# A change to a kernel

A Trainium2 kernel in raw Bass. Each change is traced through the code before it is run; then its result is given, and at the end why.

## The inputs

From the reference program:

~~~python
kernel_name = 'mk_audio_tower_d1_tok_audfeat768_r4_c40f69'
~~~

The reference program's inputs, by name, type and shape:

~~~text
x: float32 [64, 256, 192]
L0_tok_Wq: float32 [8, 16]
L0_tok_bq: float32 [8]
L0_tok_Wkv: float32 [16, 16]
L0_tok_bkv: float32 [8]
L0_attn_Wq: float32 [192, 768]
L0_attn_Wk: float32 [192, 192]
L0_attn_Wv: float32 [192, 192]
L0_attn_Wo: float32 [768, 192]
L0_ffn_in_weight: float32 [768, 192]
L0_ffn_in_bias: float32 [768]
L0_ffn_out_weight: float32 [768, 192]
~~~

## The kernel

This version passes the check below. Parts that the changes do not touch are left out, as marked.

~~~python
from contextlib import ExitStack
import numpy as np
import concourse.bass as bass
from concourse import mybir
ALU = mybir.AluOpType
ACT = mybir.ActivationFunctionType
F32 = mybir.dt.float32
F32R = mybir.dt.float32r
BF16 = mybir.dt.bfloat16
AX_X = mybir.AxisListType.X
P = 128
D = 192
D2 = D - P
DP = 2 * P
T = 16
T2 = T // 2
NH, NKV, HD = 12, 3, 64
REP = NH // NKV
DQ, DKV = NH * HD, NKV * HD
NW = DQ + 2 * P + DKV
V_COLS = slice(NW - DP, NW)
V_OF = DP - DKV
PROJ = (3, 0, 1, 2)
HID = 768
NM = HID // P
# ... lines 26 to 32 left out
GROUPS = (1, 0, 2)
B32 = 32
NB = P // B32
PIECES = ((0, 8), (8, 4))
# ... lines 37 to 40 left out
def const_tables():
# ... lines 42 to 46 left out
    blk = (token[:, None] // T2 == row[None, :] // T2)
# ... lines 48 to 57 left out
def program(nc, x, w_tok, b_tok, bq_row, w_att1, w_att2, wo, w_in1, w_in2, b_in, w_out,
# ... lines 59 to 61 left out
    with ExitStack() as ctx:
        def sb(name, shape, dt=F32):
            return ctx.enter_context(nc.sbuf_tensor(name, shape, dt))
        def sem(name):
            return ctx.enter_context(nc.semaphore(name))
        RING = [ctx.enter_context(nc.psum_tensor(f"ring{a}", [P, 1536], F32)) for a in range(2)]
        B6 = ctx.enter_context(nc.psum_tensor("bank6", [P, 512], F32))
        B7 = ctx.enter_context(nc.psum_tensor("bank7", [P, 512], F32))
        TOK_QK, TOK_REST = RING[1][:, 0:512], RING[1][:, 512:512 + DP]
# ... lines 71 to 82 stand in the diff
        bias_sc = sb("bias_sc", [P, 1])
        w_raw1, w_raw2 = sb("w_raw1", [P, NW]), sb("w_raw2", [P, NW])
        WH1, WL1, W2S = (sb(n, [P, NW], F32R) for n in ("WH1", "WL1", "W2S"))
        wo_sb = sb("wo_sb", [P, NM, D])
        win_raw = sb("win_raw", [P, 2 * HID])
        FH1, FL1, F2S = (sb(n, [P, HID], F32R) for n in ("FH1", "FL1", "F2S"))
        b_hid, wout_sb = sb("b_hid", [P, NM]), sb("wout_sb", [P, NM, D])
        x_sb = sb("x_sb", [P, 2, 2, D])
        x2_sb = sb("x2_sb", [P, 2, 2 * D2])
        qkT1, qT2, kT2 = sb("qkT1", [P, 2, DP]), sb("qT2", [P, 2, P]), sb("kT2", [P, P])
        t_q = sb("t_q", [P, 2, D])
        t_s, t_e, t_a, t_aT = (sb(n, [P, 2, P]) for n in ("t_s", "t_e", "t_a", "t_aT"))
        t_neg, t_sum, t_rs = (sb(n, [P, 2]) for n in ("t_neg", "t_sum", "t_rs"))
        t_v, h_next = sb("t_v", [P, 2, D]), sb("h_next", [P, 2, D])
        h_cur, h_wait = [sb("h_cur0", [P, D]), sb("h_cur1", [P, D])], sb("h_wait", [P, D])
        st1, mv1, ve1, rs1 = sb("st1", [P, 2, 6]), sb("mv1", [P, 2, 2]), sb("ve1", [P, 2]), sb("rs1", [P, 2])
        xn = sb("xn", [P, 2, DP])
        XH, XL = sb("XH", [P, 2, 2, P], F32R), sb("XL", [P, 2, 2, P], F32R)
        rot_c, rot_s, qkT = (sb(n, [P, 4, 2, 2, P]) for n in ("rot_c", "rot_s", "qkT"))
        m_neg, e_sum, e_rcp = (sb(n, [P, 2, NH]) for n in ("m_neg", "e_sum", "e_rcp"))
        E, EB, ET = (sb(n, [P, 2, NH * P]) for n in ("E", "EB", "ET"))
        v_tok, v_late, OT = sb("v_tok", [P, 2, DKV]), sb("v_late", [P, DKV]), sb("OT", [P, 2, DQ])
        h2, h2_kept = sb("h2", [P, 2, D]), sb("h2_kept", [P, 2, D])
        st2, mv2, ve2, rs2 = sb("st2", [P, 2, 6]), sb("mv2", [P, 2, 2]), sb("ve2", [P, 2]), sb("rs2", [P, 2])
        hn, off2 = sb("hn", [P, 2, DP]), sb("off2", [P, 1])
        HH, HL = sb("HH", [P, 2, 2, P], F32R), sb("HL", [P, 2, 2, P], F32R)
        G, out_sb = sb("G", [P, NM, 2 * P]), sb("out_sb", [P, 2, D])
# ... lines 110 to 116 stand in the diff
        vq_mm = sem("vq_mm")
        tqk_out, s_masked, s_max = (sem(n) for n in ("tqk_out", "s_masked", "s_max"))
        t_exp, t_rcp, t_norm = sem("t_exp"), sem("t_rcp"), sem("t_norm")
        aT_out, vq_out, h_out = sem("aT_out"), sem("vq_out"), sem("h_out")
        ln1_st, ln1_mv, ln1_ve, ln1_rs, xn_out = (
            sem(n) for n in ("ln1_st", "ln1_mv", "ln1_ve", "ln1_rs", "xn_out"))
        h_kept = [sem("h_kept0"), sem("h_kept1")]
        h_moved = sem("h_moved")
        xT_mm, XH_out, XL_out = sem("xT_mm"), sem("XH_out"), sem("XL_out")
        qk_mm, v_mm = sem("qk_mm"), sem("v_mm")
        rot_out, sin_out, q_out = sem("rot_out"), sem("sin_out"), sem("q_out")
        v_out, v_kept = sem("v_out"), sem("v_kept")
        sc_mm, low_mm, max_out, exp_out = sem("sc_mm"), sem("low_mm"), sem("max_out"), sem("exp_out")
# ... lines 130 to 136 stand in the diff
            sem(n) for n in ("ln2_st", "ln2_mv", "ln2_ve", "ln2_rs", "ln2_off"))
        hn_out = [sem("hn_out0"), sem("hn_out1")]
        hT_mm, HH_out, HL_out = sem("hT_mm"), sem("HH_out"), sem("HL_out")
        hid_mm = sem("hid_mm")
        gelu_out = sem("gelu_out")
        ffn_mm, res_out, stored = sem("ffn_mm"), sem("res_out"), sem("stored")
# ... lines 143 to 145 left out
        def need(eng, s, value):
            if not isinstance(value, int) or value > 0:
                eng.wait_ge(s, value)
        def wait_apart(eng, passed, *waits):
            for s, v in waits:
                need(eng, s, v)
            eng.sem_inc(passed, 1)
        def run(eng, step):
# ... lines 154 to 157 left out
                step(p, True, True, True, True)
            step(NP - 1, True, False, True, True)
            step(NP, False, False, True, True)
# ... lines 161 to 169 stand in the diff
                    sp.dma_start(x_sb[:, :, a, :], rows).then_inc(x_loaded, 16)
                    sp.dma_start(x2_sb[:, :, a * D2:(a + 1) * D2], rows[:, :, P:D]).then_inc(x_loaded, 16)
            def blocks_moved(a, q):
                for k, (s0, heads) in enumerate(PIECES):
                    c = slice(s0 * P, (s0 + heads) * P)
                    sp.wait_ge(blocks_out, 6 * q + 3 * a + 2 + k)
                    need(sp, filled[k], 64 * (2 * (q - 1) + a + 1))
                    sp.dma_start(spill[a, :, c], EB[:, a, c]).then_inc(spilled[k], 16)
                for k, (s0, heads) in enumerate(PIECES):
                    c = slice(s0 * P, (s0 + heads) * P)
                    need(sp, pv_mm, 4 * (q - 1) + 2 * a + k + 1)
                    sp.wait_ge(spilled[k], 16 * (2 * q + a + 1))
                    for j in range(NB):
                        sp.dma_start(ET[j * B32:(j + 1) * B32, a, c].rearrange("r (i e) -> r i e", i=NB),
                                     spill[a, :, c].rearrange("(i r) (j e) -> j r i e", i=NB, j=NB)[j]
                                     ).then_inc(filled[k], 16)
            def load_ahead(n):
                sp.wait_ge(s_mm, n)
                load(n)
            def store(n):
                sp.wait_ge(res_out, n + 1)
                for k in range(2):
                    sp.dma_start(out[bass.ds(2 * n, 2), k * D2:(k + 1) * D2].rearrange("a r d -> r a d"),
                                 out_sb[(1 - k) * D2:(2 - k) * D2]).then_inc(stored, 16)
            def step(p, att, ffn, fin, more):
                if ffn:
# ... lines 196 to 202 stand in the diff
            load(0)
            for dst, src in ((smask, c_mask), (ident, c_ident), (rope_kc, c_rope_kc), (rope_ks, c_rope_ks),
                             (rope_qc, c_rope_qc), (rope_qs, c_rope_qs)):
                sp.dma_start(dst[:], src).then_inc(s_const, 16)
# ... lines 207 to 209 left out
            with sp.Fori(2, NP - 2) as p:
                step(p, True, True, True, True)
            step(NP - 2, True, True, True, False)
            step(NP - 1, True, True, True, False)
            step(NP, False, True, True, False)
            step(NP + 1, False, False, True, False)
# ... lines 216 to 221 stand in the diff
            for dst, src in ((win_raw[:, 0:HID], w_in1), (win_raw[:, HID:2 * HID], w_in2), (b_hid[:], b_in),
# ... lines 223 to 233 stand in the diff
                    for s in range(REP * g, REP * (g + 1)):
                        last = nc.scalar.activation(E[:, a, s * P:(s + 1) * P], RING[a][:, s * P:(s + 1) * P], ACT.Exp,
                                                    bias=m_neg[:, a, s:s + 1], accum_out=e_sum[:, a, s:s + 1])
                    last.then_inc(exp_out, 1)
                def heads_out(q):
                    for b, c in enumerate((slice(0, 512), slice(512, DQ))):
                        heads = (c.stop - c.start) // P
                        act.wait_ge(pv_mm, 4 * q + b + 1)
                        nc.scalar.copy(OT[:, 0, c].rearrange("p (h i c) -> p h i c", h=heads, i=NB),
                                       RING[0][:, c].rearrange("p (i h c) -> p h i c", h=heads, i=NB)).then_inc(OT_out, 1)
                def tok_vq(i):
                    act.wait_ge(vq_mm, 2 * n + i + 1)
                    for k, (dst, bias) in enumerate(((t_v, bias_rows[:, 1:2]), (t_q, bias_sc[:]))):
                        r0 = (i ^ k) * (P // 2)
# ... lines 248 to 254 stand in the diff
                    act.wait_ge(ln2_off, p)
                    need(act, hT_mm, p - 1)
                    nc.scalar.activation(hn[:, 0, 0:D], h2[:, 0, :], ACT.Identity, scale=rs2[:, 0:1], bias=off2[:])
                    nc.scalar.activation(hn[:, 0, D:DP], h2[:, 0, P:D], ACT.Identity, scale=rs2[:, 0:1],
                                         bias=off2[:]).then_inc(hn_out[0], 1)
                if att:
                    act.wait_ge(h_out, p + 1)
                    need(act, h2_out, 2 * p - 1)
                    nc.scalar.copy(h_cur[0][:], h_next[:, 0, :]).then_inc(h_kept[0], 1)
                    nc.scalar.copy(h_wait[:], h_next[:, 1, :]).then_inc(h_moved, 1)
                if tok:
                    if isinstance(p, int) and p == -1:
# ... lines 267 to 284 stand in the diff
                    act.wait_ge(h_moved, p + 1)
                    need(act, h2_out, 2 * p)
                    nc.scalar.copy(h_cur[1][:], h_wait[:]).then_inc(h_kept[1], 1)
# ... lines 288 to 294 stand in the diff
                if tok:
                    act.wait_ge(xT_mm, n + 1)
                    nc.scalar.copy(XH[:].rearrange("p c a t -> p (c a t)"), B7[:]).then_inc(XH_out, 1)
                    if isinstance(p, int) and p == -1:
# ... lines 299 to 304 stand in the diff
                    for m in GELU_ORDER:
                        act.wait_ge(hid_mm, 3 * (p - 1) + m // 2 + 1)
                        nc.scalar.activation(G[:, m, :], HIDDEN[m // 2][:, (m % 2) * DP:(m % 2 + 1) * DP], ACT.Gelu,
                                             bias=b_hid[:, m:m + 1]).then_inc(gelu_out, 1)
            run(act, step)
        @block.gpsimd
        def _(pool):
# ... lines 312 to 317 stand in the diff
                    wait_apart(pool, pool_passed, (ln2_mv, done))
                    nc.gpsimd.tensor_scalar(ve2[:, a:a + 1], mv2[:, a, 1:2], EPS, None, ALU.add).then_inc(ln2_ve, 1)
                    pool.wait_ge(ln2_ve, done)
                    nc.gpsimd.tensor_tensor(rs2[:, a:a + 1], ve2[:, a:a + 1], half_neg[:, 0:1],
# ... lines 322 to 326 left out
                def rotated(a, i, done):
# ... lines 328 to 332 left out
                    nc.gpsimd.tensor_tensor(qkT[:, b, :, a], rot_c[:, b, :, a], rot_s[:, b, :, a],
                                            ALU.add).then_inc(q_out, 1)
                def probs(a, k, q):
                    g = GROUPS[k]
                    pool.wait_ge(rcp_out, 6 * q + 3 * a + k + 1)
                    e = E[:, a, 512 * g:512 * (g + 1)].rearrange("p (h k) -> p h k", h=REP)
                    r = e_rcp[:, a, REP * g:REP * (g + 1)].rearrange("p (h o) -> p h o", o=1).broadcast_to([P, REP, P])
                    nc.gpsimd.tensor_tensor(e, e, r, ALU.mult).then_inc(prob_out, 1)
                if ffn:
                    rstd2(2 * p - 1, 0)
                if att:
                    need(pool, sc_mm, 6 * p)
                    for i in range(4):
# ... lines 346 to 357 stand in the diff
                    pool.wait_ge(ln1_ve, n + 1)
                    nc.gpsimd.tensor_tensor(rs1[:], ve1[:], half_neg[:], ALU.pow).then_inc(ln1_rs, 1)
# ... lines 360 to 365 stand in the diff
            for a in range(2):
                nc.vector.memset(qT2[(1 - a) * D2:(2 - a) * D2, a, :], 0.0).then_inc(s_padded, 1)
            dve.wait_ge(s_w1, 16 * 4)
            nc.vector.tensor_scalar(wrep[:, 0, :], wrep[:, 0, :], TOK_SCALE, None, ALU.mult).then_inc(s_scaled, 1)
            nc.vector.tensor_scalar(bias_sc[:], bias_rows[:, 0:1], TOK_SCALE, None, ALU.mult).then_inc(s_scaled, 1)
            nc.vector.tensor_scalar(bqk_row[:, 0:P], bqk_row[:, 0:P], TOK_SCALE, None, ALU.mult).then_inc(s_scaled, 1)
            nc.vector.memset(bqk_row[:, P:DP], 0.0).then_inc(s_scaled, 1)
            dve.wait_ge(s_scaled, 4)
            blk_v = blk[:].rearrange("p (b s) -> p b s", s=T2)
            for j, dst in ((0, bd_qk[:, 0:P // 2]), (1, bd_qk[:, P // 2:P]),
                           (2, bd_vqv[:, 0]), (0, bd_vqv[:, 1]), (2, bd_vqv[:, 2])):
# ... lines 377 to 391 stand in the diff
                nc.vector.bn_aggr(mv[:, a, :], st[:, a, :]).then_inc(s_mv, 1)
            def normalise(src, mean_var, rs, dst, a):
                nc.vector.tensor_scalar(dst[:, a, 0:D], src[:, a, :], mean_var[:, a, 0:1], rs[:, a:a + 1],
                                        ALU.subtract, ALU.mult)
                return nc.vector.tensor_scalar(dst[:, a, D:DP], src[:, a, P:D], mean_var[:, a, 0:1], rs[:, a:a + 1],
# ... lines 397 to 402 stand in the diff
                        need(dve, q_out, 8 * p)
                    dve.wait_ge(qk_mm, 4 * p + i + 1)
                    src = RING[0][:, 512 * (i % 2):512 * (i % 2 + 1)]
                    cos = (rope_kc if b == 3 else rope_qc)[:].rearrange("p (o t) -> p o t", o=1).broadcast_to([P, 4, P])
                    nc.vector.tensor_tensor(rot_c[:, b].rearrange("p c a t -> p (c a) t"),
                                            src.rearrange("p (x t) -> p x t", t=P), cos, ALU.mult)
                    nc.vector.stream_shuffle(rot_s[:, b].rearrange("p c a t -> p (c a t)"), src, SWAP).then_inc(rot_out, 1)
# ... lines 410 to 414 left out
                def key_max(a, which):
                    for k in which:
                        g = GROUPS[k]
                        dve.wait_ge(sc_mm, 6 * p + 3 * a + k + 1)
                        nc.vector.tensor_reduce(
                            m_neg[:, a, REP * g:REP * (g + 1)],
                            RING[a][:, 512 * g:512 * (g + 1)].rearrange("p (h k) -> p h k", k=P),
                            AX_X, ALU.max, negate=True).then_inc(max_out, 1)
                def blocks_turned(a, k, q):
                    g = GROUPS[k]
# ... lines 425 to 433 stand in the diff
                        E[:, a, 512 * g:512 * (g + 1)].rearrange("p (h j r) -> p h j r", h=REP, j=NB)
                    ).then_inc(blocks_out, 1)
                def sums_inverted(a, k, q):
                    g = GROUPS[k]
# ... lines 438 to 446 stand in the diff
                def heads_out(q):
                    for b, c in enumerate((slice(0, 512), slice(512, DQ))):
                        heads = (c.stop - c.start) // P
                        dve.wait_ge(pv_mm, 4 * q + 2 + b + 1)
                        nc.vector.tensor_copy(OT[:, 1, c].rearrange("p (h i c) -> p h i c", h=heads, i=NB),
                                              RING[1][:, c].rearrange("p (i h c) -> p h i c", h=heads, i=NB)
                                              ).then_inc(OT1_out, 1)
                def attention_added(a, done):
# ... lines 455 to 461 stand in the diff
                def ffn_result():
                    dve.wait_ge(ffn_mm, 2 * (p - 1))
                    need(dve, stored, 32 * (p - 2))
# ... lines 465 to 470 stand in the diff
                    rotate(2)
                    rotate(3)
                if tok:
                    dve.wait_ge(qkT_mm, n + 1)
                    if isinstance(p, int) and p == -1:
# ... lines 476 to 484 left out
                if tok:
                    if isinstance(p, int) and p == -1:
                        dve.wait_ge(s_const, 16 * 6)
                    dve.wait_ge(s_mm, n + 1)
                    nc.vector.tensor_tensor(t_s[:], TOK_S.rearrange("p (a c) -> p a c", a=2),
                                            smask[:].rearrange("p (o c) -> p o c", o=1).broadcast_to([P, 2, P]),
# ... lines 491 to 498 stand in the diff
                    dve.wait_ge(t_exp, 2 * n + 2)
                    nc.vector.reciprocal(t_rs[:], t_sum[:]).then_inc(t_rcp, 1)
                    dve.wait_ge(t_rcp, n + 1)
# ... lines 502 to 507 stand in the diff
                    heads_out(p - 1)
# ... lines 509 to 541 stand in the diff
                                            HH[:].rearrange("p c a t -> p (c a t)").bitcast(F32),
                                            ALU.subtract).then_inc(HL_out, 1)
                if fin:
# ... lines 545 to 575 stand in the diff
                    need(dve, h2_copied, p)
                    attention_added(0, 2 * p + 1)
# ... lines 578 to 580 left out
        def _(pe):
            def group(out_ap, terms):
                for i, (lhsT, rhs) in enumerate(terms):
                    last = nc.tensor.matmul(out_ap, lhsT, rhs, start=(i == 0), stop=(i == len(terms) - 1))
                return last
            def step(p, att, tok, ffn, fin):
                n = p + 1
                first = {-1: "tok", 0: "att", 1: "ffn"}.get(p) if isinstance(p, int) else None
                def qk_projected(i):
                    b = PROJ[i]
                    if i == 0:
                        pe.wait_ge(XH_out, p + 1)
# ... lines 593 to 595 left out
                    for half in range(2):
                        c = slice((2 * b + half) * P, (2 * b + half + 1) * P)
                        for k, (w, r) in enumerate(((WH1, xh[0]), (WL1, xh[0]), (W2S, xh[1]), (WH1, xl[0]), (W2S, xl[1]))):
                            if i == 0 and half == 0 and k == 3:
                                pe.wait_ge(XL_out, p + 1)
                            last = nc.tensor.matmul(RING[0][:, 512 * (i % 2) + half * DP:512 * (i % 2) + (half + 1) * DP],
                                                    w[:, c], r, start=(k == 0), stop=(k == 4))
                    last.then_inc(qk_mm, 1)
                def v_projected():
                    if fin:
                        pe.wait_ge(gelu_out, 6 * (p - 2) + 4)
                    for a in range(2):
                        last = group(V_MM[:, a], [(t[:, k, a], w[:, V_COLS]) for t, k, w in
                                                  ((XH, 0, WH1), (XH, 0, WL1), (XH, 1, W2S), (XL, 0, WH1), (XL, 1, W2S))])
                    last.then_inc(v_mm, 1)
                def ffn_second(a, q, ms=range(NM)):
                    for m in ms:
                        if m == 0:
                            pe.wait_ge(gelu_out, 6 * q + 6)
                        last = nc.tensor.matmul(B6[:, a * D:(a + 1) * D], G[:, m, a * P:(a + 1) * P], wout_sb[:, m, :],
                                                start=(m == 0), stop=(m == NM - 1))
                    if NM - 1 in ms:
                        last.then_inc(ffn_mm, 1)
                def scores(a):
# ... lines 620 to 624 left out
                    for h in SCORE_ORDER:
# ... lines 626 to 631 left out
                        last = nc.tensor.matmul(RING[a][:, s * P:(s + 1) * P], qkT[rows, t // 2, t % 2, a],
                                                qkT[rows, 3, h // 8, a], start=True, stop=True)
                        if h in BANK_ENDS:
                            last.then_inc(sc_mm, 1)
                        if h == 9:
                            last.then_inc(low_mm, 1)
                def probs_v(a, q):
                    if tok and a == 0:
                        pe.wait_ge(h_out, n + 1)
                    if tok and a == 1:
                        pe.wait_ge(s_masked, n + 1)
                    elif fin and a == 1:
# ... lines 644 to 646 left out
                    v = v_tok[:, 0] if a == 0 else v_late[:]
                    first_8 = ET[:, a, 0:8 * P].rearrange("p (i h c) -> p i h c", i=NB, h=8)
# ... lines 649 to 663 stand in the diff
                        if j == 1:
                            need(pe, res_out, p - 1)
                        if j == 2 and att:
                            pe.wait_ge(exp_out, 6 * p + 3 + GROUPS.index(1) + 1)
# ... lines 668 to 675 left out
                        for m in (2 * j, 2 * j + 1):
                            for w, h in ((FH1, h1l), (F2S, h2l)):
                                last = nc.tensor.matmul(bank[:, (m % 2) * DP:(m % 2 + 1) * DP], w[:, m * P:(m + 1) * P], h,
                                                        start=False, stop=(m % 2 == 1 and w is F2S))
                        last.then_inc(hid_mm, 1)
                qk_columns = (slice(1, 3), slice(0, 4, 3))
                def tok_qk():
# ... lines 683 to 687 left out
                    for i in range(2):
                        dst = TOK_REST.rearrange("p (b c) -> p b c", b=4)[:, qk_columns[i]]
                        nc.tensor.matmul(dst, x2_sb[:, i], bd_qk[:], start=True, stop=True)
                    for i in range(2):
                        for a in range(2):
                            dst = TOK_QK[:, a * DP:(a + 1) * DP].rearrange("p (b c) -> p b c", b=4)[:, qk_columns[i]]
                            last = nc.tensor.matmul(dst, x_sb[:, i, a, 0:P], bd_qk[:], start=True, stop=True)
                    last.then_inc(qkT_mm, 1)
# ... lines 696 to 700 left out
                def tok_scores():
                    if isinstance(p, int) and p == -1:
                        pe.wait_ge(s_padded, 2)
# ... lines 704 to 707 left out
                    last.then_inc(s_mm, 1)
                def tok_probs_turned():
# ... lines 710 to 712 left out
                    for a in range(2):
                        last = nc.tensor.transpose(TOK_AT[:, a * P:(a + 1) * P], t_a[:, a, :], ident[:])
                    last.then_inc(aT_mm, 1)
                def tok_h():
# ... lines 717 to 719 left out
                    for a in range(2):
                        last = nc.tensor.matmul(TOK_H[:, a * D:(a + 1) * D], t_aT[:, a, :], t_v[:, a, :],
                                                start=True, stop=True)
                    last.then_inc(h_mm, 1)
                def x_turned():
                    for a in range(2):
                        pe.wait_ge(xn_out, 2 * n + a + 1)
                        for c in range(2):
                            last = nc.tensor.transpose(B7[:, (2 * c + a) * P:(2 * c + a + 1) * P],
                                                       xn[:, a, c * P:(c + 1) * P], ident[:])
                    last.then_inc(xT_mm, 1)
                def hn_turned():
# ... lines 732 to 735 left out
                    else:
                        pe.wait_ge(XL_out, NP)
                    for c in range(2):
                        for a in range(2):
                            last = nc.tensor.transpose(B7[:, (2 * c + a) * P:(2 * c + a + 1) * P],
                                                       hn[:, a, c * P:(c + 1) * P], ident[:])
                    last.then_inc(hT_mm, 1)
# ... lines 743 to 764 stand in the diff
                if tok:
                    tok_qk()
                if att:
                    qk_projected(2)
                    qk_projected(3)
                if tok:
                    tok_vq()
                if att:
# ... lines 773 to 775 left out
                if tok:
                    tok_scores()
                if att:
# ... lines 779 to 784 stand in the diff
                    ffn_second(0, p - 2, range(2, 4))
                if ffn:
# ... lines 787 to 792 stand in the diff
                if att:
                    scores(1)
                if ffn:
                    hn_turned()
                if fin:
# ... lines 798 to 803 stand in the diff
                    x_turned()
                if att:
                    output(0, p)
            run(pe, step)
def laid_out(x, tok_Wq, tok_bq, tok_Wkv, tok_bkv, Wq, Wk, Wv, Wo, in_weight, in_bias, out_weight):
# ... lines 809 to 813 left out
    return {
        "x": x,
        "w_tok": np.tile(np.concatenate([tok_Wq.T, tok_Wkv.T], axis=1), (P // T, 1)),
        "b_tok": np.tile(np.stack([tok_bq, tok_bkv], axis=1), (P // T2, 1)),
        "bq_row": np.tile(tok_bq[None, :], (P, P // T2)),
# ... lines 819 to 842 left out
~~~

## The check

Each version is built for the chip and then run in the instruction-level simulator with its race detector on. The run must end, and the outputs must be finite and agree with the reference within bounds. A version can fail by a data race, a semaphore race, a deadlock, NaN or inf, wrong values, a read of memory that it has not written, or a refusal by the build. The simulator fills memory that was never written with NaN and refuses most reads of bytes that still belong to an earlier tile.

## Change 1, to the kernel above

~~~diff
--- before.py
+++ after.py
@@ -71,12 +71,14 @@
         TOK_VQ = (B7[:, 0:2 * D], RING[1][:, 1024:1024 + 2 * D])
         TOK_S, TOK_AT, TOK_H = RING[1][:, 512 + DP:1024], B7[:, 0:DP], RING[0][:, 512:512 + 2 * D]
         HIDDEN = (RING[0][:, 1024:1536], B6[:], RING[1][:, 512:1024])
-        ATT_Y = RING[1][:, 1024:1024 + D]
+        ATT_Y, ATT_Y0 = RING[1][:, 1024:1024 + D], B6[:, 0:D]
+        FIRST_T = (B6[:], B7[:], RING[0][:, 1024:1536])
         V_MM = RING[0][:, 1024:1536].rearrange("p (a c) -> p a c", a=2)
         ident = sb("ident", [P, P])
         rope_kc, rope_ks, rope_qc, rope_qs = (sb(n, [P, P]) for n in ("rope_kc", "rope_ks", "rope_qc", "rope_qs"))
         smask, blk = sb("smask", [P, P]), sb("blk", [P, P // 2])
         half_neg, warm = sb("half_neg", [P, 2]), sb("warm", [P, 2])
+        still = sb("still", [P, 2 * D])
         wrep = sb("wrep", [P, 3, T2])
         bd_qk, bd_vqv = sb("bd_qk", [P, P]), sb("bd_vqv", [P, 3, P // 2])
         bqk_row, bias_rows = sb("bqk_row", [P, DP]), sb("bias_rows", [P, 2])
@@ -110,7 +112,7 @@
         s_const, s_w1, s_w2, s_w3 = sem("s_const"), sem("s_w1"), sem("s_w2"), sem("s_w3")
         s_scaled, s_bd, s_hi, s_lo, s_zero, s_warm = (
             sem(n) for n in ("s_scaled", "s_bd", "s_hi", "s_lo", "s_zero", "s_warm"))
-        s_warm_exp, s_padded = sem("s_warm_exp"), sem("s_padded")
+        s_warm_exp, s_padded, s_still, s_low = sem("s_warm_exp"), sem("s_padded"), sem("s_still"), sem("s_low")
         pool_passed, dve_passed = sem("pool_passed"), sem("dve_passed")
         x_loaded = sem("x_loaded")
         qkT_mm, s_mm, aT_mm, h_mm = (sem(n) for n in ("qkT_mm", "s_mm", "aT_mm", "h_mm"))
@@ -130,7 +132,7 @@
         rcp_out, prob_out = sem("rcp_out"), sem("prob_out")
         blocks_out = sem("blocks_out")
         spilled, filled = [sem("spilled_01"), sem("spilled_2")], [sem("filled_01"), sem("filled_2")]
-        norm_out = sem("norm_out")
+        norm_out, first_mm, first_out = sem("norm_out"), sem("first_mm"), sem("first_out")
         pv_mm, OT_out, OT1_out = sem("pv_mm"), sem("OT_out"), sem("OT1_out")
         y_mm, h2_out, h2_copied = sem("y_mm"), sem("h2_out"), sem("h2_copied")
         ln2_st, ln2_mv, ln2_ve, ln2_rs, ln2_off = (
@@ -161,9 +163,6 @@
             step(NP + 1, False, False, False, True)
         @block.sync
         def _(sp):
-            for dst, src in ((wrep[:].rearrange("p j s -> p (j s)"), w_tok), (blk[:], c_blk), (bias_rows[:], b_tok),
-                             (bqk_row[:, 0:P], bq_row)):
-                sp.dma_start(dst, src).then_inc(s_w1, 16)
             def load(n):
                 for a in range(2):
                     rows = x_dram[bass.ds(2 * n + a, 1)].rearrange("o r i d -> (o r) i d")
@@ -196,7 +195,11 @@
                     blocks_moved(1, p - 1)
                 if more:
                     load_ahead(p + 2)
-                if att:
+                if isinstance(p, int) and p == 0:
+                    for k in range(2):
+                        sp.sem_inc(spilled[k], 16)
+                        sp.sem_inc(filled[k], 64)
+                elif att:
                     blocks_moved(0, p)
                 if fin:
                     store(p - 2)
@@ -216,6 +219,12 @@
             sp.wait_ge(stored, 32 * NP)
         @block.scalar
         def _(act):
+            for dst, src in ((wrep[:].rearrange("p j s -> p (j s)"), w_tok), (blk[:], c_blk), (bias_rows[:], b_tok),
+                             (bqk_row[:, 0:P], bq_row)):
+                act.dma_start(dst, src).then_inc(s_w1, 16)
+            act.wait_ge(s_zero, 1)
+            act.wait_ge(s_warm_exp, 1)
+            nc.scalar.activation(warm[:, 1:2], half_neg[:, 0:1], ACT.Exp).then_inc(s_warm_exp, 1)
             act.wait_ge(x_loaded, 64)
             for dst, src in ((w_raw1, w_att1), (w_raw2, w_att2)):
                 act.dma_start(dst[:], src).then_inc(s_w2, 16)
@@ -223,11 +232,9 @@
                              (wo_sb[:], wo.rearrange("(m r) d -> r m d", r=P)),
                              (wout_sb[:], w_out.rearrange("(m r) d -> r m d", r=P))):
                 act.dma_start(dst, src).then_inc(s_w3, 16)
-            act.wait_ge(s_w2, 16 * 2)
-            nc.scalar.copy(WH1[:], w_raw1[:]).then_inc(s_hi, 1)
-            nc.scalar.copy(W2S[:], w_raw2[:]).then_inc(s_hi, 1)
             def step(p, att, tok, ffn, fin):
                 n = p + 1
+                att_first = isinstance(p, int) and p == 0
                 def score_exp(a, k):
                     g = GROUPS[k]
                     act.wait_ge(max_out, 6 * p + 3 * a + k + 1)
@@ -248,7 +255,15 @@
                         rows = slice(r0, r0 + P // 2)
                         nc.scalar.activation(dst[rows], TOK_VQ[i][rows].rearrange("p (a d) -> p a d", a=2),
                                              ACT.Identity, bias=bias[rows]).then_inc(vq_out, 1)
-                if att:
+                def first_copied(k):
+                    g = GROUPS[k]
+                    s0, heads = PIECES[g // 2]
+                    h0 = REP * g - s0
+                    act.wait_ge(first_mm, k + 1)
+                    nc.scalar.copy(
+                        ET[:, 0, s0 * P:(s0 + heads) * P].rearrange("p (i h c) -> p h i c", i=NB, h=heads)[:, h0:h0 + REP],
+                        FIRST_T[k].rearrange("p (h i c) -> p h i c", h=REP, i=NB)).then_inc(first_out, 1)
+                if att and not att_first:
                     act.wait_ge(s_warm_exp, p + 1)
                     nc.scalar.activation(warm[:, 1:2], half_neg[:, 0:1], ACT.Exp).then_inc(s_warm_exp, 1)
                 if ffn:
@@ -267,18 +282,30 @@
                         act.wait_ge(s_scaled, 4)
                     tok_vq(0)
                     tok_vq(1)
+                    if isinstance(p, int) and p == -1:
+                        act.wait_ge(s_w2, 16 * 2)
+                        nc.scalar.copy(WH1[:], w_raw1[:]).then_inc(s_hi, 1)
                     act.wait_ge(s_max, n + 1)
                     for a in range(2):
                         nc.scalar.activation(t_e[:, a, :], t_s[:, a, :], ACT.Exp, bias=t_neg[:, a:a + 1],
                                              accum_out=t_sum[:, a:a + 1]).then_inc(t_exp, 1)
+                if isinstance(p, int) and p == -1:
+                    nc.scalar.copy(W2S[:], w_raw2[:]).then_inc(s_hi, 1)
                 if att:
                     score_exp(0, 0)
+                if att and not att_first:
                     score_exp(0, 1)
                 if tok:
                     act.wait_ge(aT_mm, n + 1)
                     nc.scalar.copy(t_aT[:].rearrange("p a c -> p (a c)"), TOK_AT).then_inc(aT_out, 1)
+                if att_first:
+                    score_exp(0, 1)
                 if att:
                     score_exp(0, 2)
+                if att_first:
+                    first_copied(0)
+                    first_copied(1)
+                if att:
                     act.wait_ge(v_out, p + 1)
                     need(act, pv_mm, 4 * p)
                     nc.scalar.copy(v_late[:], v_tok[:, 1]).then_inc(v_kept, 1)
@@ -288,7 +315,11 @@
                 if ffn:
                     act.wait_ge(hT_mm, p)
                     nc.scalar.copy(HH[:].rearrange("p c a t -> p (c a t)"), B7[:]).then_inc(HH_out, 1)
-                if att:
+                if att_first:
+                    first_copied(2)
+                    score_exp(1, 0)
+                    heads_out(p)
+                elif att:
                     for k in range(NKV):
                         score_exp(1, k)
                     heads_out(p)
@@ -299,6 +330,9 @@
                         act.wait_ge(s_w3, 16 * 5)
                         nc.scalar.copy(FH1[:], win_raw[:, 0:HID]).then_inc(s_hi, 1)
                         nc.scalar.copy(F2S[:], win_raw[:, HID:2 * HID]).then_inc(s_hi, 1)
+                if att_first:
+                    score_exp(1, 1)
+                    score_exp(1, 2)
                 if ffn:
                     act.wait_ge(s_warm, p)
                     nc.scalar.activation(warm[:, 0:1], warm[:, 0:1], ACT.Gelu).then_inc(s_warm, 1)
@@ -312,6 +346,7 @@
             nc.gpsimd.memset(half_neg[:], -0.5).then_inc(s_zero, 1)
             nc.gpsimd.memset(warm[:, 0:1], 0.0).then_inc(s_warm, 1)
             nc.gpsimd.memset(warm[:, 1:2], 0.0).then_inc(s_warm_exp, 1)
+            nc.gpsimd.memset(still[:], 0.0).then_inc(s_still, 1)
             def step(p, att, tok, ffn, fin):
                 n = p + 1
                 def rstd2(done, a):
@@ -346,12 +381,18 @@
                         rotated(0, i, i + 1)
                     for i in range(4):
                         rotated(1, i, i + 5)
+                if att and not (isinstance(p, int) and p == 0):
                     probs(0, 1, p)
                     probs(0, 2, p)
                 if ffn:
                     rstd2(2 * p, 1)
                     wait_apart(pool, pool_passed, (h2_out, 2 * p), (res_out, p - 1))
                     nc.gpsimd.tensor_copy(h2_kept[:], h2[:]).then_inc(h2_copied, 1)
+                if isinstance(p, int) and p == -1:
+                    pool.wait_ge(s_hi, 2)
+                    nc.gpsimd.tensor_tensor(W2S[D2:P, :], w_raw2[D2:P, :], W2S[D2:P, :].bitcast(F32),
+                                            ALU.subtract).then_inc(s_low, 1)
+                    pool.wait_ge(s_low, 1)
                 if tok:
                     wait_apart(pool, pool_passed, (ln1_mv, 2 * n + 2))
                     nc.gpsimd.tensor_scalar(ve1[:], mv1[:, :, 1], EPS, None, ALU.add).then_inc(ln1_ve, 1)
@@ -360,6 +401,13 @@
                 if att:
                     for k in range(NKV):
                         probs(1, k, p)
+                if isinstance(p, int) and p == 0:
+                    pool.wait_ge(s_hi, 4)
+                    nc.gpsimd.tensor_tensor(FL1[:], win_raw[:, 0:HID], FH1[:].bitcast(F32), ALU.subtract).then_inc(s_low, 1)
+                    pool.wait_ge(s_low, 2)
+                    nc.gpsimd.tensor_tensor(F2S[D2:P, :], win_raw[D2:P, HID:2 * HID], F2S[D2:P, :].bitcast(F32),
+                                            ALU.subtract).then_inc(s_low, 1)
+                    pool.wait_ge(s_low, 3)
             run(pool, step)
         @block.vector
         def _(dve):
@@ -377,15 +425,8 @@
                 nc.vector.tensor_tensor(dst.rearrange("p (b s) -> p b s", s=T2), blk_v,
                                         wrep[:, j:j + 1, :].broadcast_to([P, 8, T2]), ALU.mult).then_inc(s_bd, 1)
             def attention_lo():
-                dve.wait_ge(s_hi, 2)
+                dve.wait_ge(s_hi, 1)
                 nc.vector.tensor_tensor(WL1[:], w_raw1[:], WH1[:].bitcast(F32), ALU.subtract).then_inc(s_lo, 1)
-                nc.vector.tensor_tensor(W2S[D2:P, :], w_raw2[D2:P, :], W2S[D2:P, :].bitcast(F32),
-                                        ALU.subtract).then_inc(s_lo, 1)
-            def ffn_lo():
-                dve.wait_ge(s_hi, 4)
-                nc.vector.tensor_tensor(FL1[:], win_raw[:, 0:HID], FH1[:].bitcast(F32), ALU.subtract).then_inc(s_lo, 1)
-                nc.vector.tensor_tensor(F2S[D2:P, :], win_raw[D2:P, HID:2 * HID], F2S[D2:P, :].bitcast(F32),
-                                        ALU.subtract).then_inc(s_lo, 1)
             def stats(src, st, mv, a, s_st, s_mv, done):
                 nc.vector.bn_stats(st[:, a, :], src[:, a, :]).then_inc(s_st, 1)
                 wait_apart(dve, dve_passed, (s_st, done))
@@ -397,6 +438,7 @@
                                                ALU.subtract, ALU.mult)
             def step(p, att, tok, ffn, fin):
                 n = p + 1
+                att_first = isinstance(p, int) and p == 0
                 def rotate(i):
                     b = PROJ[i]
                     if i == 0:
@@ -425,9 +467,9 @@
                     s0, heads = PIECES[g // 2]
                     h0 = REP * g - s0
                     if a == 0 and k == 0:
-                        dve.wait_ge(norm_out, q + 1)
+                        dve.wait_ge(norm_out, q + 3)
                     else:
-                        dve.wait_ge(prob_out, 5 * q + 3 * a + k)
+                        dve.wait_ge(prob_out, 5 * q + 3 * a + k - 2)
                     need(dve, spilled[g // 2], 16 * (2 * (q - 1) + a + 1))
                     nc.vector.transpose(
                         EB[:, a, s0 * P:(s0 + heads) * P].rearrange("p (j h c) -> p h j c", j=NB, h=heads)[:, h0:h0 + REP],
@@ -438,9 +480,9 @@
                     dve.wait_ge(exp_out, 6 * q + 3 * a + k + 1)
                     own = slice(REP * g, REP * (g + 1))
                     nc.vector.reciprocal(e_rcp[:, a, own], e_sum[:, a, own]).then_inc(rcp_out, 1)
-                def first_probs(q):
-                    g = GROUPS[0]
-                    dve.wait_ge(rcp_out, 6 * q + 1)
+                def normalised(k, q):
+                    g = GROUPS[k]
+                    dve.wait_ge(rcp_out, 6 * q + k + 1)
                     e = E[:, 0, 512 * g:512 * (g + 1)].rearrange("p (h k) -> p h k", h=REP)
                     r = e_rcp[:, 0, REP * g:REP * (g + 1)].rearrange("p (h o) -> p h o", o=1).broadcast_to([P, REP, P])
                     nc.vector.tensor_tensor(e, e, r, ALU.mult).then_inc(norm_out, 1)
@@ -455,7 +497,7 @@
                     dve.wait_ge(y_mm, done)
                     if a == 0:
                         need(dve, hn_out[0], (done - 1) // 2 if isinstance(done, int) else p)
-                    nc.vector.tensor_tensor(h2[:, a, :], ATT_Y, h_cur[a][:], ALU.add).then_inc(h2_out, 1)
+                    nc.vector.tensor_tensor(h2[:, a, :], ATT_Y0 if att_first and a == 0 else ATT_Y, h_cur[a][:], ALU.add).then_inc(h2_out, 1)
                 def attention_stats(a, done):
                     dve.wait_ge(h2_out, done)
                     stats(h2, st2, mv2, a, ln2_st, ln2_mv, done)
@@ -465,6 +507,28 @@
                     dve.wait_ge(h2_copied, p - 1)
                     nc.vector.tensor_tensor(out_sb[:], B6[:, 0:2 * D].rearrange("p (a d) -> p a d", a=2), h2_kept[:],
                                             ALU.add).then_inc(res_out, 1)
+                def x_lo():
+                    dve.wait_ge(XH_out, n + 1)
+                    nc.vector.tensor_tensor(XL[:].rearrange("p c a t -> p (c a t)"), B7[:],
+                                            XH[:].rearrange("p c a t -> p (c a t)").bitcast(F32),
+                                            ALU.subtract).then_inc(XL_out, 1)
+                def h_added():
+                    dve.wait_ge(h_mm, n + 1)
+                    need(dve, h_moved, n)
+                    nc.vector.tensor_tensor(h_next[:], TOK_H.rearrange("p (a d) -> p a d", a=2), t_q[:],
+                                            ALU.add).then_inc(h_out, 1)
+                def h_stats():
+                    dve.wait_ge(h_out, n + 1)
+                    for a in range(2):
+                        nc.vector.bn_stats(st1[:, a, :], h_next[:, a, :]).then_inc(ln1_st, 1)
+                    wait_apart(dve, dve_passed, (ln1_st, 2 * n + 2))
+                    for a in range(2):
+                        nc.vector.bn_aggr(mv1[:, a, :], st1[:, a, :]).then_inc(ln1_mv, 1)
+                def x_normalised():
+                    dve.wait_ge(ln1_rs, n + 1)
+                    need(dve, xT_mm, n)
+                    for a in range(2):
+                        normalise(h_next, mv1, rs1, xn, a).then_inc(xn_out, 1)
                 if att:
                     rotate(0)
                     rotate(1)
@@ -491,8 +555,6 @@
                                             ALU.add).then_inc(s_masked, 1)
                     dve.wait_ge(s_masked, n + 1)
                     nc.vector.tensor_reduce(t_neg[:], t_s[:], AX_X, ALU.max, negate=True).then_inc(s_max, 1)
-                    if isinstance(p, int) and p == -1:
-                        attention_lo()
                 if att:
                     key_max(0, (0,))
                 if tok:
@@ -502,6 +564,8 @@
                     need(dve, aT_mm, n)
                     nc.vector.tensor_tensor(t_a[:], t_e[:], t_rs[:].rearrange("p (a o) -> p a o", o=1).broadcast_to([P, 2, P]),
                                             ALU.mult).then_inc(t_norm, 1)
+                    if isinstance(p, int) and p == -1:
+                        attention_lo()
                 if att:
                     key_max(0, (1,))
                 if ffn:
@@ -509,33 +573,39 @@
                 if att:
                     key_max(0, (2,))
                     sums_inverted(0, 0, p)
-                if isinstance(p, int) and p == 0:
-                    ffn_lo()
-                if att:
+                if att_first:
+                    normalised(0, p)
+                    h_added()
                     sums_inverted(0, 1, p)
-                    first_probs(p)
+                    normalised(1, p)
+                    h_stats()
+                    sums_inverted(0, 2, p)
+                    normalised(2, p)
+                    dve.sem_inc(blocks_out, 3)
+                elif att:
+                    sums_inverted(0, 1, p)
+                    normalised(0, p)
                     blocks_turned(0, 0, p)
                 if ffn:
                     dve.wait_ge(h_kept[1], p)
                     attention_added(1, 2 * p)
-                if att:
+                if att and not att_first:
                     sums_inverted(0, 2, p)
                     blocks_turned(0, 1, p)
                 if ffn:
                     attention_stats(1, 2 * p)
-                if att:
+                if att and not att_first:
                     blocks_turned(0, 2, p)
                 if ffn:
                     dve.wait_ge(ln2_rs, 2 * p)
                     need(dve, hT_mm, p - 1)
                     normalise(h2, mv2, rs2, hn, 1).then_inc(hn_out[1], 1)
-                if tok:
-                    dve.wait_ge(h_mm, n + 1)
-                    need(dve, h_moved, n)
-                    nc.vector.tensor_tensor(h_next[:], TOK_H.rearrange("p (a d) -> p a d", a=2), t_q[:],
-                                            ALU.add).then_inc(h_out, 1)
+                if tok and not att_first:
+                    h_added()
                 if att:
                     key_max(1, (0,))
+                if att_first:
+                    x_normalised()
                 if ffn:
                     dve.wait_ge(HH_out, p)
                     nc.vector.tensor_tensor(HL[:].rearrange("p c a t -> p (c a t)"), B7[:],
@@ -545,31 +615,22 @@
                     ffn_result()
                 if att:
                     key_max(1, (1,))
-                if tok:
-                    dve.wait_ge(h_out, n + 1)
-                    for a in range(2):
-                        nc.vector.bn_stats(st1[:, a, :], h_next[:, a, :]).then_inc(ln1_st, 1)
-                    wait_apart(dve, dve_passed, (ln1_st, 2 * n + 2))
-                    for a in range(2):
-                        nc.vector.bn_aggr(mv1[:, a, :], st1[:, a, :]).then_inc(ln1_mv, 1)
+                if tok and not att_first:
+                    h_stats()
                 if att:
                     key_max(1, (2,))
                     sums_inverted(1, 0, p)
-                if tok:
-                    dve.wait_ge(ln1_rs, n + 1)
-                    need(dve, xT_mm, n)
-                    for a in range(2):
-                        normalise(h_next, mv1, rs1, xn, a).then_inc(xn_out, 1)
+                if tok and not att_first:
+                    x_normalised()
+                if att_first:
+                    x_lo()
                 if att:
                     sums_inverted(1, 1, p)
                     blocks_turned(1, 0, p)
                     sums_inverted(1, 2, p)
                     blocks_turned(1, 1, p)
-                if tok:
-                    dve.wait_ge(XH_out, n + 1)
-                    nc.vector.tensor_tensor(XL[:].rearrange("p c a t -> p (c a t)"), B7[:],
-                                            XH[:].rearrange("p c a t -> p (c a t)").bitcast(F32),
-                                            ALU.subtract).then_inc(XL_out, 1)
+                if tok and not att_first:
+                    x_lo()
                 if att:
                     blocks_turned(1, 2, p)
                     dve.wait_ge(h_kept[0], p + 1)
@@ -649,15 +710,30 @@
                     last_4 = ET[:, a, 8 * P:NH * P].rearrange("p (i h c) -> p i h c", i=NB, h=4)
                     for b, halves in enumerate((((0, first_8[:, :, 0:4]), (1, first_8[:, :, 4:8])),
                                                 ((2, last_4[:, :, 0:2]), (2, last_4[:, :, 2:4])))):
-                        pe.wait_ge(filled[b], 64 * (2 * q + a + 1))
+                        if first == "att":
+                            pe.wait_ge(first_out, 2 + b)
+                        else:
+                            pe.wait_ge(filled[b], 64 * (2 * q + a + 1))
                         n_cols = (512, 256)[b]
                         for k, (g, src) in enumerate(halves):
                             last = nc.tensor.matmul(RING[a][k * HD:(k + 1) * HD, 512 * b:512 * b + n_cols],
                                                     v[:, g * HD:(g + 1) * HD], src.rearrange("p i h c -> p i (h c)"),
                                                     start=True, stop=True)
                         last.then_inc(pv_mm, 1)
+                def first_probs_turned(k):
+                    g = GROUPS[k]
+                    pe.wait_ge(norm_out, k + 1)
+                    for h in range(REP):
+                        c = slice((REP * g + h) * P, (REP * g + h + 1) * P)
+                        last = nc.tensor.transpose(FIRST_T[k][:, h * P:(h + 1) * P], E[:, 0, c], ident[:])
+                    last.then_inc(first_mm, 1)
+                def kept_warm(count):
+                    for _ in range(count):
+                        nc.tensor.matmul(B6[:, 0:2 * D], still[:, 0:P], still[:], start=True, stop=True)
                 def ffn_first():
                     pe.wait_ge(HH_out, p)
+                    if first == "ffn":
+                        pe.wait_ge(s_low, 3)
                     for j, bank in enumerate(HIDDEN):
                         if j == 0 and att:
                             pe.wait_ge(exp_out, 6 * p + 3)
@@ -743,22 +819,25 @@
                 def output(a, q):
                     if first == "att":
                         pe.wait_ge(s_w3, 16 * 5)
-                    if a == 0:
+                        pe.wait_ge(h_out, n + 1)
+                    elif a == 0:
                         pe.wait_ge(exp_out, 6 * q + 6)
                     else:
                         pe.wait_ge(h2_out, 2 * q + 1)
+                    y = ATT_Y0 if first == "att" else ATT_Y
                     for t in range(6):
                         if t % 4 == 0:
                             pe.wait_ge(OT_out if a == 0 else OT1_out, 2 * q + t // 4 + 1)
-                        last = nc.tensor.matmul(ATT_Y, OT[:, a, t * P:(t + 1) * P], wo_sb[:, t, :],
+                        last = nc.tensor.matmul(y, OT[:, a, t * P:(t + 1) * P], wo_sb[:, t, :],
                                                 start=(t == 0), stop=(t == 5))
                     last.then_inc(y_mm, 1)
                 if first == "tok":
+                    pe.wait_ge(s_still, 1)
+                    kept_warm(2)
                     pe.wait_ge(s_bd, 5)
                 if first == "att":
-                    pe.wait_ge(s_lo, 2)
-                if first == "ffn":
-                    pe.wait_ge(s_lo, 4)
+                    pe.wait_ge(s_lo, 1)
+                    pe.wait_ge(s_low, 1)
                 if att:
                     qk_projected(0)
                     qk_projected(1)
@@ -779,6 +858,8 @@
                     scores(0)
                 if ffn:
                     probs_v(1, p - 1)
+                if first == "tok":
+                    kept_warm(3)
                 if tok:
                     tok_probs_turned()
                 if fin:
@@ -787,6 +868,11 @@
                     output(1, p - 1)
                 if tok:
                     tok_h()
+                if first == "tok":
+                    kept_warm(4)
+                if first == "att":
+                    first_probs_turned(0)
+                    first_probs_turned(1)
                 if fin:
                     ffn_second(0, p - 2, range(4, NM))
                     ffn_second(1, p - 2, range(3))
@@ -798,6 +884,8 @@
                     ffn_second(1, p - 2, range(3, NM))
                 if ffn:
                     ffn_first()
+                if first == "att":
+                    first_probs_turned(2)
                 if att:
                     probs_v(0, p)
                 if tok:
~~~

### Trace

1. Hunks in order.
 - Views: `ATT_Y0` is `B6[:, 0:D]`. `FIRST_T` is B6, B7 and RING[0] columns 1024:1536. New `still` holds 384 fp32.
 - New semaphores: `s_still`, `s_low`, `first_mm`, `first_out`.
 - SP: the four `s_w1` loads move to ScalarE's queue. At p=0 `blocks_moved(0, 0)` becomes `sem_inc` of spilled (16) and filled (64).
 - ScalarE: an early Exp; WH1/W2S copies move into p=-1; `first_copied` writes ET; p=0 order changes.
 - GpSimd: memset of `still`; no `probs(0, ·)` at p=0; it makes the low W2S half, FL1 and the low F2S half.
 - VectorE: `attention_lo` shrinks and moves; `ffn_lo` goes; constants +3 and -2; p=0 is reordered.
 - TensorE: `first_probs_turned`, `kept_warm`, p=0 `output` into B6, other startup waits.

2. Space. `still` adds 1,536 bytes per partition. The largest printed tensors are E/EB/ET (36,864), rot_c/rot_s/qkT (24,576) and the five weight tensors (24,320). Adding the rest gives roughly 165 KiB, under the 208 KiB the Trainium skill gives as usable in its SBUF page. PSUM stays 2 × 6,144 + 2 × 2,048 bytes; the views add none.

3. Early Exp. It reads `half_neg` after `s_zero` 1. `s_warm_exp` goes 1 by memset, 2 by this Exp. Step p=0 skips its own, and p=1 waits for 2. The count closes.

4. Weights. ScalarE waits `s_w2` 32, copies WH1 (`s_hi` 1) and later W2S (`s_hi` 2). VectorE waits 1 and makes WL1 (`s_lo` 1). GpSimd waits 2 and rewrites W2S rows 64:128 (`s_low` 1). TensorE waits both at p=0. FH1 and F2S bring `s_hi` to 4; GpSimd then raises `s_low` to 2 and 3, and `ffn_first` at p=1 waits 3. The GpSimd operands are all SBUF. Is a GpSimd write into F32R legal? The Trainium skill does not say; the operation is an ordinary subtract.

5. Can p=-1 lock? GpSimd waits `s_hi` 2, which ScalarE gives after `s_max` and its exps. VectorE reaches `s_max` without GpSimd's `ln1_rs`. It then gets `t_exp`, gives `t_norm`, and `attention_lo` needs only WH1. `kept_warm` waits `s_still` 1 and writes B6, which nothing reads at p=-1. No cycle.

6. Counts. `prob_out` rises 3 at q=0, then 5 per q. For q=0, a=1, k=0 the wait is 0+3+0-2 = 1, right. For q=1, a=0, k=1 it is 5+1-2 = 4, the first after 3. For q=2, a=1, k=2 it is 10+3+2-2 = 13 = 3+5+5, right. `norm_out` is 3 after q=0, then one per q: q+3 = 4 at q=1, right. `rcp_out` at q=0 gives 1, 2, 3 to `normalised(0..2)`.

7. Filler increments. `blocks_out` gets 3 from VectorE; `blocks_moved(1, 0)` waits 5 and 6, met after the transposes of groups (1,0),(1,1) and then (1,2). `spilled[k]` is 16, the a=1 DMA makes 32, and SP waits 16·2 = 32. `filled[k]` is 64, four DMAs make 128, and `probs_v(1, 0)` waits 128. At q=1 VectorE waits spilled 16 for EB[:, 0], which nobody has read before. Can a DMA meet that 16 instead? SP runs `sem_inc` at p=0 before it issues that DMA at p=1, so 16 is already there. The DMA page warns that a DMA semaphore must be 0 at first DMA use; here it is 16 or 64. Full-count arithmetic still holds, but this stays a small risk.

8. First transposes. k=0 writes B6, k=1 B7, k=2 RING[0] 1024:1536, after `norm_out` 1, 2, 3. B7 held `TOK_AT`; `tok_h`, earlier on TensorE, consumes the `t_aT` copied from it, though its wait lines are left out. RING[0] 1024:1536 held scores of group 2: `norm_out` 3 follows `rcp_out` 3, hence `exp_out` 3, and `key_max(0, (2,))` is earlier on VectorE. Four fp32 transposes per bank accumulate nothing.

9. Copies. GROUPS = (1, 0, 2): k=0 fills heads 4:8 of the eight-head piece, k=1 heads 0:4, k=2 the four-head piece. `first_out` 2 therefore completes b=0 and 3 completes b=1, as `probs_v` waits. The full transpose gives [key, head, token]; the rearrangement to (i h c) stores token 32i+c, which `heads_out` inverts. E[:, 0] is rewritten by ScalarE at p=1 only after it waited for every `first_mm`.

10. Reuse. `x_turned` overwrites B7 after `probs_v(0)` waited `first_out` 2. `output(0, 0)` overwrites B6 after `OT_out` 1, behind all copies on ScalarE. RING[0] 512:896 holds `TOK_H`; `probs_v` waits `h_out` 2 before overwriting it. ET fills at q=1 wait `pv_mm` 1 and 2.

11. Progress at p=0. VectorE: `normalised(0)`, then `h_added` needs `h_mm` 2. ScalarE copies t_aT right after `score_exp(0, 0)`, so TensorE reaches `tok_h`; `h_moved` 1 is given earlier. `h_stats` gives `ln1_mv` 4, and GpSimd, without `probs(0, ·)`, gives `ln1_rs` 2. After `scores(1)` VectorE normalises x. ScalarE does `first_copied(2)`, `score_exp(1, 0)`, `heads_out`, XH, then `score_exp(1, 1)`. VectorE asks `exp_out` 4, then `x_lo`, then `exp_out` 5 and 6: the same order. `output(0, 0)` gives `y_mm` 1. No printed cycle.

12. The dropped wait. `output(0, q)` used to make TensorE wait `exp_out` 6q+6, and `XH_out` used to follow all `score_exp(1, ·)`. At p=0 neither holds: XH precedes `score_exp(1, 1)`, which reads RING[1] 0:512. At p=1 `tok_qk` writes RING[1] 0:512. Is that ordered? VectorE's `XL_out` 2 precedes its wait for `exp_out` 5, so it does not help. Only `tok_qk`'s own head could hold the wait, and those lines are left out. Columns 512:768 are safe, since `score_exp(1, 0)` precedes XH.

13. Other consequences. `output(1, 0)` writes RING[1] 1024 after `h2_out` 1, which VectorE gives after `exp_out` 6. `ffn_first` writes B6 after `HH_out`, behind the `h2` read of `ATT_Y0`. `V_MM` at p=1 follows `OT_out` 2, behind `first_copied(2)`.

14. Weighing. No printed line fails: counts, layouts and startup order all close. The riskiest new printed access is the RING[0] transpose over scores, closed by `pe.wait_ge(norm_out, k + 1)`. The chief alternative is a race of `tok_qk` at p=1 with `score_exp(1, 1)`, should its unseen waits not cover `exp_out`. The forecast is a pass, with that reserve.

Verdict before the run: it passes the check (chance of passing: 66 in 100).

### Result

The version passed the check.

## Why change 1 passed

A near version failed with a data race:

~~~text
RaceCondition: Serialization hazard (Pool instruction with Q7 core 0 reading SBUF partitions 64-79 then Pool instruction with Q7 core 4 reading SBUF partitions 64-79): the earlier instruction is Pool instruction #10 and engine Pool is only synchronized with Pool instructions through #8 when the current instruction issues; two Q7 cores both reading, or both writing, the same 16 SBUF partitions at the same time can corrupt data and hang the Pool engine (seen on trn2 hardware). Make the Pool engine wait for the earlier instruction's completion before it issues the current one.
Earlier instruction:
[cut]
~~~

From that version to this one:

~~~diff
--- before.py
+++ after.py
@@ -393,4 +393,5 @@
                     nc.gpsimd.tensor_tensor(W2S[D2:P, :], w_raw2[D2:P, :], W2S[D2:P, :].bitcast(F32),
                                             ALU.subtract).then_inc(s_low, 1)
+                    pool.wait_ge(s_low, 1)
                 if tok:
                     wait_apart(pool, pool_passed, (ln1_mv, 2 * n + 2))
@@ -404,6 +405,8 @@
                     pool.wait_ge(s_hi, 4)
                     nc.gpsimd.tensor_tensor(FL1[:], win_raw[:, 0:HID], FH1[:].bitcast(F32), ALU.subtract).then_inc(s_low, 1)
+                    pool.wait_ge(s_low, 2)
                     nc.gpsimd.tensor_tensor(F2S[D2:P, :], win_raw[D2:P, HID:2 * HID], F2S[D2:P, :].bitcast(F32),
                                             ALU.subtract).then_inc(s_low, 1)
+                    pool.wait_ge(s_low, 3)
             run(pool, step)
         @block.vector
~~~

The riskiest place is GpSimd's new half-height work. `W2S[D2:P, :]` starts at partition 64, and Q7 cores are counted from the operand's start, so core 0 serves partitions 64-79. In a full-height Pool instruction core 4 serves those partitions.

The message states the rule: two Q7 cores both reading, or both writing, the same 16 partitions must not overlap. The Trainium skill's GPSIMD page adds that consecutive Pool instructions are not a barrier between cores.

The near version lacked the three `pool.wait_ge(s_low, ...)` lines. Its message has core 0 reading 64-79, then core 4 reading 64-79. The likely pair is the W2S subtract and the next full-height one, `nc.gpsimd.tensor_scalar(ve1[:], mv1[:, :, 1], ...)`. The `wait_apart` between them waits on `ln1_mv`, a VectorE count that does not include the subtract's completion.

`pool.wait_ge(s_low, 1)` closes that pair. `pool.wait_ge(s_low, 2)` parts the full-height FL1 subtract from the F2S half, and `pool.wait_ge(s_low, 3)` parts that half from the full-height work at p=1. The last two gaps alone were not run.

Before the change both halves ran on VectorE, so no Q7 core took part.

The trace in hindsight. The forecast was right, but no step weighed the Q7 hazard. Step 4 saw "GpSimd then raises `s_low` to 2 and 3" and asked only about F32R; GpSimd's own waits on `s_low` were not examined. Steps 6 to 11 closed the counts, layouts and order.

Step 12 is false in "Only `tok_qk`'s own head could hold the wait": `qk_projected(0)` precedes it on TensorE and also has left-out lines, so those could hold it too.

The run settles that the simulator found no race in the open pair of step 12 and accepted the GpSimd write into F32R of step 4. Step 7's doubt, DMA semaphores already at 16 or 64 at first DMA use, is not settled for the chip. Step 12 rests on left-out lines, as does part of step 8.

To carry over. When work on a partition range starting above 0 moves to GpSimd, map the Q7 cores from that start and check that a completion wait parts it from each neighbouring Pool instruction on the same partitions.
